# Mamba selective-scan block followed by layer-normed SwiGLU feed-forward

A Trainium2 kernel in raw Bass, and a series of changes to it. Each change is traced through the code, then its result is given.

The rows are cut into `NCH` chunks of `T` = 512 tokens, and every compute engine walks each chunk in 64 beats, one per pair of state n and channel block m. For each beat gpsimd multiplies `du` by the spread B row into `dbu`, scalar forms the decay by an `Exp`, and vector runs `tensor_tensor_scan` into one half of `h`; gpsimd then saves each state's last column, or zeros where a sequence ends, to `carry` for the next chunk. The tensor engine runs the projections, turns the states so that vector can sum them in `acc`, and runs the convolution as matmuls of `taps` with four shifted copies of `xin`, which DMAs lay out in `xs`. The output projection, both norms and the SwiGLU of earlier chunks, along with the front of the chunk after, are fitted between these beats. All order across engines comes from counted semaphores such as `h_ready`, `dbu_ready`, `carry_saved`, `kp_ready` and `nmr_ready`.

## The inputs

The reference program's inputs, by name, type and shape:

~~~text
L0_attn_x: float32 [4, 2048, 256]
L0_attn_W_in: float32 [256, 1024]
L0_attn_conv_w: float32 [512, 4]
L0_attn_conv_b: float32 [512]
L0_attn_W_x: float32 [512, 48]
L0_attn_W_dt: float32 [16, 512]
L0_attn_b_dt: float32 [512]
L0_attn_A_log: float32 [512, 16]
L0_attn_D: float32 [512]
L0_attn_W_out: float32 [512, 256]
L0_ffn_w_gate: int32 [768, 256]
L0_ffn_w_up: int32 [768, 256]
L0_ffn_w_down: int32 [256, 768]
~~~

## The kernel

This version passes the check below. Parts that the changes do not touch are left out, as marked.

~~~python
from contextlib import ExitStack
import numpy as np
import concourse.bass as bass
from concourse import mybir
F32 = mybir.dt.float32
F32R = mybir.dt.float32r
F16 = mybir.dt.float16
I32 = mybir.dt.int32
ALU = mybir.AluOpType
ACT = mybir.ActivationFunctionType
P = 128
T = 512
TT = T // P
KCONV = 4
HALO = KCONV - 1
LN_EPS = 1e-5
W_SCALE = 1.0 / 127.0
EXP_SET = "natural_log_exp_and_others"
SILU_SET = "silu_and_others"
FILL_AT = {"xin0": (-1, -1), "xin1": (0, 0), "xin2": (2, 3), "yt0": (4,), "yt1": (5,), "yt2": (5,), "conv0": (7,),
           "xin3": (8, 9), "yt3": (8,), "conv1": (11,), "o0": (13, 13, 14, 14), "o1": (14, 14, 14, 14),
           "o2": (16, 16, 16, 16), "o3": (16, 16, 17, 17), "conv2": (17,), "res0": (19, 19), "conv3": (21,),
# ... lines 23 to 28 left out
FILLS = list(FILL_AT)
FRONT = ("xin", "conv", "res", "dtb", "ct", "dt")
F_FILLS = [name for name in FILLS if name.rstrip("0123456789") in FRONT]
K_FILLS = [name for name in FILLS if name not in F_FILLS]
NF, NK = len(F_FILLS), len(K_FILLS)
F_AT = {name: n for n, name in enumerate(F_FILLS)}
K_AT = {name: n for n, name in enumerate(K_FILLS)}
FILL_BANKS, HT_BANKS = 3, 3
TURN_AT = (0, 0, 1, 2)
READ_AT = {"xin0": 2, "xin1": 4, "xin2": 6, "yt0": 7, "yt1": 7, "yt2": 7, "conv0": 10, "xin3": 13, "yt3": 9,
# ... lines 39 to 43 left out
BEAT = {"gate y": [10, 13, 13, 13], "times u": [49, 52, 55, 63], "first sum": [7, 8, 9, 10], "x1 low": [31, 31],
        "mean": [18, 62], "rstd": [20, 64], "shift": [22, 66], "norm": [24, 68], "silu uz": 33, "silu gate": 39}
FIRST_FILLS = ["xin0", "xin1", "xin2", "xin3", "conv0", "res0", "conv1", "res1", "conv2", "res2", "conv3", "res3",
               "dtb", "dt0", "dt1", "dt2", "dt3", "ct"]
FIRST_AT = {name: n for n, name in enumerate(FIRST_FILLS)}
FIRST_BANKS = FILL_BANKS + HT_BANKS
assert sorted(FIRST_FILLS) == sorted(F_FILLS)
assert len(FIRST_FILLS) % FIRST_BANKS == 0
STORE_AT = max(BEAT["norm"][1] + 1 - 64, 0)
AHEAD = 2
SILUS = sorted(BEAT[name] for name in ("silu uz", "silu gate"))
SAVE_AT = 3
assert all(b - a > AHEAD + 1 for a, b in zip(SILUS, SILUS[1:]))
def due(names, beat):
    return [name for name in names if READ_AT[name] == beat]
def tiles_due(kind, beat):
    return [n for n, at in enumerate(BEAT[kind]) if at == beat]
def mamba_swiglu(nc, x, x_t, w_in, conv_w, conv_b, w_x, w_dt, b_dt, a_log, d_skip, w_out, w_gate_t, w_up_t,
                 w_down_t, out):
    rows, DM = x.shape
    DI = w_out.shape[0]
    NS = a_log.shape[1]
    R = w_dt.shape[0]
    HID = w_down_t.shape[0]
    SEQ = 2048
    NCH = rows // T
    PER_SEQ = SEQ // T
    KK, DB, HB = DM // P, DI // P, HID // P
    NH = NS * DB
    NSUM = (NS - 1) * TT
    NHT = NS * TT
    PIECE = 2
    NB = NS // PIECE
    assert conv_w.shape == (P, DI // (P // KCONV))
    assert PER_SEQ == 4
    assert NH == NHT and DB == TT == 4 and KK == 2 and HB == 6 and NS == 16 and R == 16
    XB, XC = 32, 64
    XD = XC + NS
    GROUP = P // KCONV
    GROUPS = P // GROUP
    DBU = 4
# ... lines 85 to 87 left out
    b_rows = nc.dram_tensor("b_rows", [NS, T], F32, kind="Internal").ap()
    with ExitStack() as ctx:
        def sb(name, shape, dt=F32):
            return ctx.enter_context(nc.sbuf_tensor(name, shape, dt))
        def bank(name):
            return ctx.enter_context(nc.psum_tensor(name, [P, T], F32))
        def sem(name):
            return ctx.enter_context(nc.semaphore(name))
# ... lines 96 to 106 left out
        d_s = sb("d_s", [P, DB])
        taps = sb("taps", [P, DB, GROUPS, GROUP])
        eye = sb("eye", [P, GROUP])
        ident = sb("ident", [P, P])
        eps_s = sb("eps_s", [P, 1])
        xt_s = sb("xt_s", [P, KK, T])
        xin = sb("xin", [P, DB, HALO + T + HALO])
        xs = sb("xs", [P, GROUPS, T])
        u = sb("u", [P, 2, DB, T])
# ... lines 116 to 140 left out
        taps_ready, a_exp, a_ready, w_ready = sem("taps_ready"), sem("a_exp"), sem("a_ready"), sem("w_ready")
        da_ready, dbu_ready, h_ready = sem("da_ready"), sem("dbu_ready"), sem("h_ready")
        ht_ready, acc_begun, acc_done = sem("ht_ready"), sem("acc_begun"), sem("acc_done")
        carry_saved, zeros_set = sem("carry_saved"), sem("zeros_set")
        first_loaded = [sem(f"first_loaded{m}") for m in range(DB)]
        eye_ready, xs_loaded = sem("eye_ready"), sem("xs_loaded")
        xt_loaded, fp_ready, xin_ready = sem("xt_loaded"), sem("fp_ready"), sem("xin_ready")
        res_raw, conv_raw, u_ready, z_ready = sem("res_raw"), sem("conv_raw"), sem("u_ready"), sem("z_ready")
# ... lines 149 to 157 left out
        res2_done, mean_ready, sq_done = sem("res2_done"), sem("mean_ready"), sem("sq_done")
        rstd_step, nmr_ready, x1_ready = sem("rstd_step"), sem("nmr_ready"), sem("x1_ready")
        o_ready, out_stored = sem("o_ready"), sem("out_stored")
        block = ctx.enter_context(nc.Block())
        def integers(n):
            return acc[:, n, :, :].rearrange("p t d -> p (t d)")[:, 0:KK * HID].rearrange("p (k n) -> p k n", k=KK)
        def high16(k):
            return kb[:, HB - KK + k, :].bitcast(F16)[:, 0:T]
        squares = kb[:, HB - 1, :].bitcast(mybir.dt.bfloat16).rearrange("p (t d) -> p t d", t=TT)
        def xt_place(c):
            return kb[:, 0:KK, :] if isinstance(c, int) and c == 1 else xt_s[:, :, :]
        def tap_rows(c, m, rows):
            if isinstance(c, int) and c == 0 and m:
                return (h[rows, 0, :, 0:T], h[rows, 1, :, 0:T], dbu[rows, :, :])[m - 1]
            return xs[rows, :, :]
        def after(eng, semaphore, value):
            if not isinstance(value, int) or value > 0:
                eng.wait_ge(semaphore, value)
        def fill_bank(name):
            return fill_banks[FILLS.index(name) % FILL_BANKS]
        def front_bank(c, name):
            if isinstance(c, int) and c == 0:
                return (fill_banks + ht)[FIRST_AT[name] % FIRST_BANKS]
            return fill_bank(name)
        def front_filled(c, name):
            if isinstance(c, int) and c == 0:
                return FIRST_AT[name] + 1
            return c * NF + (F_AT[name] + 1)
        def ahead(beat):
            for start in SILUS:
                if start < beat <= start + AHEAD:
                    return beat - start - 1
            return None
        def times_u(eng, unit, c, par, m):
            if m == 0:
                eng.wait_ge(u_ready, c + 1)
            d = delta[:, par, m, :]
            eng.wait_ge(relu_ready, c * DB + m + 1)
            eng.wait_ge(softplus_step, (c * DB + m + 1) * 3)
            unit.tensor_tensor(d, d, du[:, par, m, :], ALU.add).then_inc(delta_ready, 1)
            eng.wait_ge(delta_ready, c * DB + m + 1)
            unit.tensor_tensor(du[:, par, m, :], d, u[:, par, m, :], ALU.mult).then_inc(du_ready, 1)
        def steps(eng, step):
            step(0, 0, None)
            step(1, 1, None)
            with eng.Fori(0, (NCH - 4) // 2) as j:
                step(2 * j + 2, 0, j)
                step(2 * j + 3, 1, j)
            step(NCH - 2, 0, None)
            step(NCH - 1, 1, None)
        @block.sync
        def _(sp):
            def load_xt(c):
                sp.dma_start(xt_place(c), xt_v[:, :, bass.ds(c * T, T)]).then_inc(xt_loaded, 16)
            def tokens(flat, start):
                return flat[bass.ds(start, T * DM)].rearrange("(t p d) -> p t d", p=P, t=TT)
            def load_x(c, par):
                sp.dma_start(xr[:, par, :, :], tokens(x_flat, c * (T * DM))).then_inc(xr_loaded[par], 16)
            def store(c, par):
                sp.wait_ge(o_ready, TT * (c + 1))
                sp.dma_start(tokens(out_flat, c * (T * DM)), xr[:, par, :, :]).then_inc(out_stored, 16)
            def shift_xin(c, m):
                if m == 0 or isinstance(c, int) and c == 0:
                    sp.wait_ge(xin_ready, c * (DB + 1) + (m + 2))
                else:
                    sp.wait_ge(fp_ready, c * NF + (F_AT[f"conv{m - 1}"] + 1))
                for k in range(KCONV):
                    sp.dma_start(tap_rows(c, m, slice(k, P, KCONV)), xin[:, m, k:k + T])\
                        .then_inc(first_loaded[m] if isinstance(c, int) and c == 0 else xs_loaded, 16)
            def write_b(c):
                for half in range(2):
                    after(sp, b_loaded[half], 8 * NB * c)
                after(sp, xd_ready, 2 * c + 2)
                sp.dma_start(b_rows, xd[XB:XB + NS, :]).then_inc(b_written, 16)
            def spread_b(c, p, later=0):
                if p == 0:
                    after(sp, b_written, c * 16 + 16 * (later + 1))
                    if later:
                        after(sp, dbu_ready, (c * 8 + (NB - 1)) * (NH // 8))
                else:
                    after(sp, dbu_ready, c * NH + (later * NH + (p - 1) * PIECE * DB))
                sp.dma_start(brep[:, p % 2, :, :],
                             b_rows[p * PIECE:(p + 1) * PIECE, :].partition_broadcast(P))\
                    .then_inc(b_loaded[p % 2], 16)
            load_xt(0)
            w_in_v = w_in.rearrange("(k p) n -> p k n", p=P)
            sp.dma_start(win_s[:, :, 0:DI], w_in_v[:, :, 0:DI]).then_inc(win_loaded, 16)
            sp.dma_start(convw_s[:, :, :], conv_w.rearrange("p (m g) -> p m g", m=DB)).then_inc(conv_loaded, 16)
            sp.dma_start(convb_s[:, :], conv_b).then_inc(conv_loaded, 16)
# ... lines 247 to 266 left out
            SP_ORDER = [kind for _, kind in sorted(
                [(PIECE * DB * (p - 1), ("b", p)) for p in range(2, NB)]
                + [(NH - PIECE * DB + PIECE * DB * p, ("next b", p)) for p in range(2)]
                + [(max(READ_AT[f"xin{m}"] - 1, FILL_AT[f"conv{m - 1}"][-1] + 1 if m else 0), ("xin", m))
                   for m in range(DB)]
                + [(STORE_AT, ("store", 0)), (STORE_AT + 6, ("load x", 0))]
                + [(max(FILL_AT["xin3"][-1], FILL_AT["res3"][-1]) + 1, ("xt", 0)),
                   (max(READ_AT["dtb"], PIECE * DB * (NB - 2) + 1), ("write b", 0))])]
            def step(i, par, j):
                first, last = [isinstance(i, int) and i == c for c in (0, NCH - 1)]
                for kind, n in SP_ORDER:
                    if kind == "b":
                        spread_b(i, n)
                    elif kind == "next b" and not last:
                        spread_b(i, n, 1)
                    elif kind == "xin" and not last:
                        shift_xin(i + 1, n)
                    elif kind == "write b" and not last:
                        write_b(i + 1)
                    elif kind == "store" and not (isinstance(i, int) and i < 2):
                        store(i - 2, par)
                    elif kind == "load x" and not (isinstance(i, int) and i < 2):
                        sp.wait_ge(out_stored, 16 * (i - 1))
                        load_x(i, par)
                    elif kind == "xt" and not (isinstance(i, int) and i + 2 >= NCH):
                        after(sp, fp_ready, (i + 1) * NF + max(F_AT[name] for name in ("xin3", "res3")) + 1)
                        load_xt(i + 2)
# ... lines 294 to 303 left out
        def _(pe):
            taken = {}
            for m in range(4):
                taken[f"xin{m}"] = (xin_ready, DB + 1, m + 2)
                taken[f"conv{m}"] = (conv_raw, DB, m + 1)
                taken[f"res{m}"] = (res_raw, DB, m + 1)
# ... lines 310 to 320 left out
            def wait_bank(i, name):
                if isinstance(i, int) and i == -1:
                    if FIRST_AT[name] >= FIRST_BANKS:
                        s, _, count = taken[FIRST_FILLS[FIRST_AT[name] - FIRST_BANKS]]
                        pe.wait_ge(s, count)
                    return
                n, back_by, seen = FILLS.index(name), 0, False
                while True:
                    n -= FILL_BANKS
                    if n < 0:
                        n = max(k for k in range(len(FILLS)) if (k - n) % FILL_BANKS == 0)
                        back_by += 1
                        if isinstance(i, int) and i - back_by < -1:
                            return
                    front = FILLS[n] in F_FILLS
                    later = (1 if front else -1) - back_by
# ... lines 337 to 340 left out
                    if front or not back_by:
                        return
                    seen = True
            def in_proj(c, name, m, k):
                if k == 0:
                    pe.wait_ge(xt_loaded, 16 * (c + 1))
                    wait_bank(c - 1, name)
                mm = nc.tensor.matmul(front_bank(c, name)[:, :], win_s[:, k, m * P:(m + 1) * P], xt_place(c)[:, k, :],
                                      start=(k == 0), stop=(k == KK - 1))
                if k == KK - 1:
                    mm.then_inc(fp_ready, 1)
            def conv(c, name, m):
                if isinstance(c, int) and c == 0:
                    pe.wait_ge(first_loaded[m], 16 * KCONV)
                else:
                    if m + 1 < DB:
                        pe.wait_ge(xin_ready, c * (DB + 1) + (m + 3))
                    pe.wait_ge(xs_loaded, 16 * KCONV * DB * (c - 1) + 16 * KCONV * (m + 1))
                wait_bank(c - 1, name)
                for g in range(GROUPS):
                    mm = nc.tensor.matmul(front_bank(c, name)[g * GROUP:(g + 1) * GROUP, :], taps[:, m, g, :],
                                          tap_rows(c, m, slice(0, P))[:, g, :], start=True, stop=True)
                mm.then_inc(fp_ready, 1)
            def dt_b(c, par, m):
                if m == 0:
                    pe.wait_ge(u_ready, c + 1)
                    wait_bank(c - 1, "dtb")
                mm = nc.tensor.matmul(front_bank(c, "dtb")[0:XD, :], wx_s[:, m, :], u[:, par, m, :],
                                      start=(m == 0), stop=(m == DB - 1))
                if m == DB - 1:
                    mm.then_inc(fp_ready, 1)
            def turn_c(c):
                pe.wait_ge(xd_ready, 2 * c + 2)
                wait_bank(c - 1, "ct")
                for t in range(TT):
                    mm = nc.tensor.matmul(front_bank(c, "ct")[:, t * NS:(t + 1) * NS], xd[XC:XC + NS, t * P:(t + 1) * P],
                                          ident[XC:XC + NS, XC:XC + NS], start=True, stop=True)
                mm.then_inc(fp_ready, 1)
            def dt_proj(c, name, m):
                pe.wait_ge(xd_ready, 2 * c + 2)
                wait_bank(c - 1, name)
                nc.tensor.matmul(front_bank(c, name)[:, :], wdt_s[:, m * P:(m + 1) * P], xd[0:R + 1, :],
                                 start=True, stop=True).then_inc(fp_ready, 1)
            def turn_sum(c, name, par, m):
                pe.wait_ge(acc_done, (c + 1) * NSUM)
                wait_bank(c + 1, name)
                for t in range(TT):
                    mm = nc.tensor.transpose(fill_bank(name)[:, t * P:(t + 1) * P],
                                             acc[:, par, t, m * P:(m + 1) * P], ident[:, :])
                mm.then_inc(kp_ready, 1)
            def out_proj(c, name, t, m):
                if m == 0:
                    pe.wait_ge(y_ready, (c + 1) * DB)
                    wait_bank(c + 1, name)
                mm = nc.tensor.matmul(fill_bank(name)[:, 0:DM], kb[:, m, t * P:(t + 1) * P], wout_s[:, m, :],
                                      start=(m == 0), stop=(m == DB - 1))
                if m == DB - 1:
                    mm.then_inc(kp_ready, 1)
            def turn_x1(c, name, par, k):
                pe.wait_ge(x1_ready, (c + 1) * TT)
                wait_bank(c + 1, name)
                for t in range(TT):
                    mm = nc.tensor.transpose(fill_bank(name)[:, t * P:(t + 1) * P],
                                             xr[:, par, t, k * P:(k + 1) * P], ident[:, :])
                mm.then_inc(kp_ready, 1)
            def hidden(c, name, w, n, k):
                if k == 0:
                    pe.wait_ge(high_ready, (c + 1) * KK)
                    pe.wait_ge(low_ready, (c + 1) * KK)
                    wait_bank(c + 1, name)
                for half in range(2):
                    mm = nc.tensor.matmul(fill_bank(name)[:, :], w[:, k, n * P:(n + 1) * P], x1t[:, half, k, :],
                                          start=(k == 0 and half == 0), stop=(k == KK - 1 and half == 1))
                if k == KK - 1:
                    mm.then_inc(kp_ready, 1)
            def down(c, name, t, n):
                if n == 0:
                    pe.wait_ge(hid_ready, (c + 1) * HB)
                    wait_bank(c + 1, name)
                mm = nc.tensor.matmul(fill_bank(name)[:, 0:DM], kb[:, n, t * P:(t + 1) * P], wd_s[:, n, :],
                                      start=(n == 0), stop=(n == HB - 1))
                if n == HB - 1:
                    mm.then_inc(kp_ready, 1)
            def fill_ahead(i, beat):
                for m in range(DB):
                    for k, at in enumerate(FILL_AT[f"xin{m}"]):
                        if at == beat - NH:
                            in_proj(i + 2, f"xin{m}", m, k)
# ... lines 429 to 460 left out
            def turn(i, q):
                n, t = q // TT, q % TT
                pe.wait_ge(h_ready, i * NH + (n + 1) * DB)
                before = ht_before(q)
                if 0 <= before < TT:
                    pe.wait_ge(acc_begun, i * TT + before + 1)
                else:
                    after(pe, acc_done, i * NSUM + (before if before < 0 else before - TT) + 1)
                for m in range(DB):
                    mm = nc.tensor.transpose(ht[q % HT_BANKS][:, m * P:(m + 1) * P],
                                             h[:, n % 2, m, t * P:(t + 1) * P], ident[:, :])
                mm.then_inc(ht_ready, 1)
            def ht_before(q):
                return q - HT_BANKS if q >= HT_BANKS else max(p for p in range(NHT) if (p - q) % HT_BANKS == 0) - NHT
            def turns(i, beat):
                n = beat // TT - 1
                for t in range(TT):
                    if TURN_AT[t] == beat % TT:
                        turn(i - 1 if n < 0 else i, (NS - 1 if n < 0 else n) * TT + t)
# ... lines 480 to 505 left out
            def step(i, par, j):
                first, last = [isinstance(i, int) and i == c for c in (0, NCH - 1)]
                for beat in range(NH):
                    if not first or beat >= DB:
                        turns(i, beat)
                    fill(i, 1 - par, beat, not last, not first)
                    if not (isinstance(i, int) and i + 2 >= NCH):
                        fill_ahead(i, beat)
# ... lines 514 to 519 left out
        def _(act):
            def copy(dst, src):
                return nc.scalar.activation(dst, src, ACT.Copy)
            def front(c, par, beat, j):
                if beat == 0:
                    start = T + HALO * ((j + 1) % 2) if j is not None and par == 0 else T
                    after(act, xin_ready, c * (DB + 1))
                    copy(xin[:, :, 0:HALO], xin[:, :, bass.ds(start, HALO)]).then_inc(xin_ready, 1)
                read_front(c, par, due(F_FILLS, beat))
            def read_front(c, par, names):
                for name in names:
# ... lines 531 to 533 left out
                    if name[:3] == "xin":
                        act.wait_ge(xin_ready, c * (DB + 1) + 1)
                        copy(xin[:, m, HALO:HALO + T], b[:, :]).then_inc(xin_ready, 1)
                    elif name[:3] == "res":
                        after(act, y_ready, (c - 2) * DB + m + 1)
# ... lines 539 to 559 left out
            def silu_uz(c, par):
                nc.scalar.preload_act_table_set(SILU_SET)
                act.wait_ge(conv_raw, (c + 1) * DB)
                nc.scalar.activation(u[:, par, :, :], u[:, par, :, :], ACT.Silu).then_inc(u_ready, 1)
                act.wait_ge(res_raw, (c + 1) * DB)
                nc.scalar.activation(z[:, par, :, :], z[:, par, :, :], ACT.Silu).then_inc(z_ready, 1)
                nc.scalar.preload_act_table_set(EXP_SET)
            def silu_g(c):
                nc.scalar.preload_act_table_set(SILU_SET)
                act.wait_ge(gate_raw, (c + 1) * HB)
                nc.scalar.activation(kb[:, :, :], kb[:, :, :], ACT.Silu).then_inc(gate_ready, 1)
                nc.scalar.preload_act_table_set(EXP_SET)
            def minus_mean(c, which):
                act.wait_ge((res1_done, res2_done)[which], (c + which + 1) * TT)
                if which:
                    act.wait_ge(nmr_ready, 2 * c + 1)
                elif isinstance(c, int):
                    after(act, nmr_ready, 2 * c)
                nc.scalar.activation(neg_mean[:, :], row_sum[:, which, :], ACT.Copy, scale=-1.0 / DM)\
                    .then_inc(mean_ready, 1)
# ... lines 580 to 593 left out
            def normalise(c, par, which, done):
                act.wait_ge(nmr_ready, 2 * c + which + 1)
                for t in range(TT):
                    nc.scalar.activation(xr[:, par, t, :], xr[:, par, t, :], ACT.Identity, bias=nmr[:, t:t + 1],
                                         scale=rstd[:, t:t + 1]).then_inc(done, 1)
# ... lines 599 to 616 left out
            def tile_norm(c, par, which, t):
# ... lines 618 to 629 left out
                nc.scalar.activation(rstd[:, t:t + 1], rstd[:, t:t + 1], ACT.Exp, scale=-0.5).then_inc(rstd_step, 1)
                act.wait_ge(nmr_ready, 2 * c + k + 1)
                nc.scalar.activation(xr[:, par, t, :], xr[:, par, t, :], ACT.Identity, bias=nmr[:, t:t + 1],
                                     scale=rstd[:, t:t + 1]).then_inc((x1_ready, o_ready)[which], 1)
            def norms(c, par, beat):
                for which in tiles_due("mean", beat):
                    minus_mean(c, which)
                for which in tiles_due("rstd", beat):
                    reciprocal_std(c, par, which)
                for which in tiles_due("norm", beat):
                    normalise(c, par, which, (x1_ready, o_ready)[which])
            def exp(i, par, beat):
# ... lines 642 to 649 left out
                else:
                    dst = da_ahead[:, slot, :]
                    window = SILUS.index(beat - slot - 1)
                    used = (SILUS[window - 1] - (0 if window else NH)) + 1 + slot
                after(act, h_ready, i * NH + used + 1)
                nc.scalar.activation(dst[:, :], delta[:, par, m, :], ACT.Exp, scale=a_s[:, m, n:n + 1])\
                    .then_inc(da_ready, 1)
            def begin_sum(i, par, q):
                act.wait_ge(ct_ready, i + 1)
                act.wait_ge(ht_ready, i * NHT + q + 1)
                nc.scalar.activation(acc[:, par, q, :], ht[q % HT_BANKS][:, :], ACT.Copy, scale=ct[:, par, q, 0:1])\
                    .then_inc(acc_begun, 1)
            nc.scalar.preload_act_table_set(SILU_SET)
            act.wait_ge(conv_loaded, 32)
            act.wait_ge(tiles_set, 5)
            copy(xin[:, :, 0:HALO], xin[:, :, T:T + HALO]).then_inc(xin_ready, 1)
            read_front(0, 0, FIRST_FILLS[:FIRST_AT["conv3"] + 1])
            act.wait_ge(conv_raw, DB)
# ... lines 668 to 676 left out
            def step(i, par, j):
                first, last = [isinstance(i, int) and i == c for c in (0, NCH - 1)]
                for beat in range(NH):
                    if ahead(beat) is None:
                        exp(i, par, beat)
                    for t in tiles_due("first sum", beat):
                        begin_sum(i, par, t)
                    if not (isinstance(i, int) and i < 2):
                        norms(i - 2, par, NH + beat)
                    if not first:
                        back(i - 1, 1 - par, beat)
                    if not last:
                        front(i + 1, 1 - par, beat, j)
                    if beat in SILUS:
                        for b in range(beat + 1, beat + 1 + AHEAD):
                            exp(i, par, b)
                    if beat == BEAT["silu uz"] and not last:
                        silu_uz(i + 1, 1 - par)
                    if beat == BEAT["silu gate"] and not first:
                        silu_g(i - 1)
            steps(act, step)
            for beat in range(NH):
                if beat == READ_AT["gate0"]:
                    nc.scalar.preload_act_table_set(SILU_SET)
                norms(NCH - 2, NCH % 2, NH + beat)
                back(NCH - 1, (NCH - 1) % 2, beat)
                if beat == READ_AT["gate5"]:
                    nc.scalar.preload_act_table_set(EXP_SET)
        @block.gpsimd
        def _(pool):
            nc.gpsimd.memset(ident[:, :], 0.0).then_inc(ident_zero, 1)
            pool.wait_ge(ident_zero, 1)
            nc.gpsimd.affine_select(out=ident[:, :], in_=ident[:, :], compare_op=ALU.not_equal, fill=1.0, base=0,
                                    pattern=[[-1, P]], channel_multiplier=1).then_inc(ident_ready, 1)
            def gate_y(c, par, m):
                if m == 0:
                    pool.wait_ge(z_ready, c + 1)
                pool.wait_ge(skip_done, c * DB + m + 1)
                nc.gpsimd.tensor_tensor(kb[:, m, :], kb[:, m, :], z[:, par, m, :], ALU.mult).then_inc(y_ready, 1)
            def times_b(i, par, beat):
                n, m = beat // DB, beat % DB
                if n == 0:
                    pool.wait_ge(du_ready, i * DB + m + 1)
                if n % PIECE == 0 and m == 0:
                    piece = n // PIECE
                    pool.wait_ge(b_loaded[piece % 2], 8 * NB * i + 16 * (piece // 2 + 1))
                after(pool, h_ready, i * NH + beat + 1 - DBU)
                nc.gpsimd.tensor_tensor(dbu[:, beat % DBU, :], du[:, par, m, :],
                                        brep[:, n // PIECE % 2, n % PIECE, :], ALU.mult).then_inc(dbu_ready, 1)
            def shift(c, which):
                pool.wait_ge(mean_ready, 2 * c + which + 1)
                pool.wait_ge(rstd_step, 2 * (2 * c + which + 1))
                nc.gpsimd.tensor_tensor(nmr[:, :], neg_mean[:, :], rstd[:, :], ALU.mult).then_inc(nmr_ready, 1)
            def save_carry(i, n, ends):
                start = T - 1 + ends
                nc.gpsimd.tensor_copy(carry[:, n, :], h[:, n % 2, :, bass.ds(start, 1)].rearrange("p m o -> p (m o)"))\
                    .then_inc(carry_saved, 1)
            def step(i, par, j):
                first, last = [isinstance(i, int) and i == c for c in (0, NCH - 1)]
                if j is None:
                    ends, ended = [int(c % PER_SEQ == PER_SEQ - 1) for c in (i, i - 1)]
                else:
                    ends, ended = ((j + 1) % 2, 0) if par else (0, j % 2)
                for beat in range(NH):
                    times_b(i, par, beat)
                    n = beat // DB - 1
                    if beat % DB == SAVE_AT and n >= 0:
                        save_carry(i, n, ends)
                    elif beat == SAVE_AT and not first:
                        save_carry(i - 1, NS - 1, ended)
                    for which in [] if first else tiles_due("shift", beat):
                        shift(i - 1, which)
                    for which in [] if isinstance(i, int) and i < 2 else tiles_due("shift", NH + beat):
                        shift(i - 2, which)
                    for m in [] if first else tiles_due("gate y", beat):
                        gate_y(i - 1, 1 - par, m)
                    for m in [] if last else tiles_due("times u", beat):
                        times_u(pool, nc.gpsimd, i + 1, 1 - par, m)
            nc.gpsimd.memset(h[:, :, :, T:T + 1], 0.0).then_inc(zeros_set, 1)
            pool.wait_ge(zeros_set, 1)
            steps(pool, step)
            for beat in range(NH):
                for which in tiles_due("shift", NH + beat):
                    shift(NCH - 2, which)
        @block.vector
        def _(dve):
            def residual(c, par, name, which):
                n, t = K_AT[name], int(name[-1])
                dve.wait_ge(kp_ready, c * NK + n + 1)
                nc.vector.scalar_tensor_tensor(out=xr[:, par, t, :], in0=fill_bank(name)[:, 0:DM], scalar=1.0,
                                               in1=xr[:, par, t, :], op0=ALU.mult, op1=ALU.add,
                                               accum_out=row_sum[:, which, t:t + 1])\
                    .then_inc((res1_done, res2_done)[which], 1)
            def back(c, par, beat):
                alone = isinstance(c, int) and c == NCH - 1
                for name in due(K_FILLS, beat):
                    n, m = K_AT[name], int(name[-1])
                    if name[:2] == "yt":
                        dve.wait_ge(kp_ready, c * NK + n + 1)
                        nc.vector.scalar_tensor_tensor(out=kb[:, m, :], in0=u[:, par, m, :], scalar=d_s[:, m:m + 1],
                                                       in1=fill_bank(name)[:, :], op0=ALU.mult, op1=ALU.add)\
                            .then_inc(skip_done, 1)
                        if alone:
                            dve.wait_ge(z_ready, c + 1)
                            dve.wait_ge(skip_done, c * DB + m + 1)
                            nc.vector.tensor_tensor(kb[:, m, :], kb[:, m, :], z[:, par, m, :], ALU.mult)\
                                .then_inc(y_ready, 1)
                    elif name[:2] == "up":
# ... lines 785 to 788 left out
                        dve.wait_ge(kp_ready, c * NK + n + 1)
                        nc.vector.scalar_tensor_tensor(out=kb[:, m, :], in0=fill_bank(name)[:, :], scalar=W_SCALE,
                                                       in1=kb[:, m, :], op0=ALU.mult, op1=ALU.mult)\
                            .then_inc(hid_ready, 1)
                    elif name[0] == "o":
                        if m == 0:
                            dve.wait_ge(xr_loaded[par], 8 * (c - par) + 16)
                        residual(c, par, name, 0)
                        if alone:
                            tile_shift(c, 0, m)
                    elif name[:4] == "down":
                        residual(c, par, name, 1)
                        if alone:
                            tile_shift(c, 1, m)
                for k in tiles_due("x1 low", beat):
                    dve.wait_ge(high_cut, c * KK + k + 1)
                    nc.vector.tensor_tensor(x1t[:, 1, k, :], fill_bank(f"x1t{k}")[:, :], high16(k), ALU.subtract)\
                        .then_inc(low_ready, 1)
            def tile_shift(c, which, t):
                k = which * TT + t
                dve.wait_ge((res1_done, res2_done)[which], (c + which) * TT + t + 1)
                dve.wait_ge(nmr_ready, 2 * c + (TT if which else 0))
                nc.vector.tensor_scalar(neg_mean[:, t:t + 1], row_sum[:, which, t:t + 1], -1.0 / DM, None, ALU.mult)\
                    .then_inc(mean_ready, 1)
                dve.wait_ge(rstd_step, 2 * (2 * c + k + 1))
                nc.vector.scalar_tensor_tensor(out=nmr[:, t:t + 1], in0=neg_mean[:, t:t + 1], scalar=1.0,
                                               in1=rstd[:, t:t + 1], op0=ALU.mult, op1=ALU.mult)\
                    .then_inc(nmr_ready, 1)
            def scan(i, beat):
                n, m = beat // DB, beat % DB
                slot = ahead(beat)
                dve.wait_ge(da_ready, i * NH + beat + 1)
                dve.wait_ge(dbu_ready, i * NH + beat + 1)
                after(dve, ht_ready, i * NHT + (n - 1) * TT)
                after(dve, carry_saved, i * NS + n - 1)
                nc.vector.tensor_tensor_scan(h[:, n % 2, m, 0:T], da[beat % 2][:, :] if slot is None
                                             else da_ahead[:, slot, :], dbu[:, beat % DBU, :],
                                             carry[:, n, m:m + 1], ALU.mult, ALU.add).then_inc(h_ready, 1)
            def sum_states(i, par, q):
                n, t = q // TT, q % TT
                if n == 0:
                    return
                dve.wait_ge(ht_ready, i * NHT + q + 1)
                if n == 1:
                    dve.wait_ge(acc_begun, i * TT + t + 1)
                else:
                    dve.wait_ge(acc_done, i * NSUM + q - 2 * TT + 1)
                nc.vector.scalar_tensor_tensor(out=acc[:, par, t, :], in0=ht[q % HT_BANKS][:, :],
                                               scalar=ct[:, par, t, n:n + 1], in1=acc[:, par, t, :],
                                               op0=ALU.mult, op1=ALU.add).then_inc(acc_done, 1)
            nc.vector.memset(carry[:, :, :], 0.0).then_inc(tiles_set, 1)
            nc.vector.memset(xin[:, :, T:T + 2 * HALO], 0.0).then_inc(tiles_set, 1)
            nc.vector.memset(wx_s[:, :, R:XB], 0.0).then_inc(tiles_set, 1)
            nc.vector.memset(wx_s[:, :, XB + NS:XC], 0.0).then_inc(tiles_set, 1)
            nc.vector.memset(ones_row[:, :], 0.0).then_inc(ones_set, 1)
            dve.wait_ge(ones_set, 1)
            nc.vector.memset(ones_row[0:XB, :], 1.0).then_inc(ones_set, 1)
            dve.wait_ge(ones_set, 2)
            nc.vector.memset(ones_row[0:R, :], 0.0).then_inc(ones_set, 1)
            dve.wait_ge(ones_set, 3)
            nc.vector.memset(eps_s[:, :], LN_EPS).then_inc(tiles_set, 1)
            nc.vector.memset(row_sum[:, :, :], 0.0).then_inc(res2_done, TT)
            dve.wait_ge(res2_done, TT)
            dve.wait_ge(tiles_set, 5)
            dve.wait_ge(ident_ready, 1)
            dve.wait_ge(conv_loaded, 32)
            nc.vector.tensor_reduce(eye[:, :], ident[:, :].rearrange("p (j k) -> p j k", k=KCONV), mybir.AxisListType.X,
                                    ALU.add).then_inc(eye_ready, 1)
            dve.wait_ge(eye_ready, 1)
            for m in range(DB):
                for g in range(GROUPS):
                    nc.vector.tensor_scalar(taps[:, m, g, :], eye[:, :], convw_s[:, m, g:g + 1], None, ALU.mult)\
                        .then_inc(taps_ready, 1)
            dve.wait_ge(w_loaded, 16 * 4)
            for n, w in enumerate((wg_s, wu_s)):
                nc.vector.tensor_copy(w[:, :, :], integers(n).bitcast(I32)).then_inc(w_ready, 1)
            nc.vector.tensor_scalar(wd_s[:, :, :], wd_s[:, :, :].bitcast(I32), W_SCALE, None, ALU.mult)\
                .then_inc(w_ready, 1)
            dve.wait_ge(a_exp, 1)
            nc.vector.tensor_scalar(a_s[:, :, :], a_s[:, :, :], -1.0, None, ALU.mult).then_inc(a_ready, 1)
            for m in range(DB):
                times_u(dve, nc.vector, 0, 0, m)
            def step(i, par, j):
                first = isinstance(i, int) and i == 0
                for beat in range(NH):
                    scan(i, beat)
                    if beat > DB:
                        sum_states(i, par, beat - DB - 1)
                    elif not first:
                        sum_states(i - 1, 1 - par, NHT - DB - 1 + beat)
                    if not first:
                        back(i - 1, 1 - par, beat)
            steps(dve, step)
            for q in range(NHT - DB - 1, NHT):
                sum_states(NCH - 1, (NCH - 1) % 2, q)
            for beat in range(NH):
                back(NCH - 1, (NCH - 1) % 2, beat)
def groups_apart(w):
    xin, res = w[:, :w.shape[1] // 2], w[:, w.shape[1] // 2:]
    xin = xin.reshape(w.shape[0], -1, KCONV, P // KCONV).swapaxes(2, 3).reshape(xin.shape)
    return np.concatenate([xin, res], axis=1)
def taps_first(w):
    group = P // KCONV
    return w.reshape(-1, group, KCONV).transpose(1, 2, 0).reshape(P, -1)
def kernel(L0_attn_x, L0_attn_W_in, L0_attn_conv_w, L0_attn_conv_b, L0_attn_W_x, L0_attn_W_dt, L0_attn_b_dt,
           L0_attn_A_log, L0_attn_D, L0_attn_W_out, L0_ffn_w_gate, L0_ffn_w_up, L0_ffn_w_down):
    import numpy as np
    import concourse.bacc as bacc
    from concourse import mybir as mb
    from concourse.bass_utils import run_bass_kernel_spmd
    x = np.ascontiguousarray(L0_attn_x)
    rows = x.reshape(-1, x.shape[-1])
    arrays = {
        "x": rows, "x_t": np.ascontiguousarray(rows.T),
        "w_in": groups_apart(np.asarray(L0_attn_W_in)), "conv_w": taps_first(np.asarray(L0_attn_conv_w)),
        "conv_b": np.asarray(L0_attn_conv_b).reshape(-1, P).T, "w_x": L0_attn_W_x,
        "w_dt": L0_attn_W_dt, "b_dt": L0_attn_b_dt, "a_log": L0_attn_A_log,
        "d_skip": np.asarray(L0_attn_D).reshape(-1, P).T, "w_out": L0_attn_W_out,
        "w_gate_t": np.asarray(L0_ffn_w_gate).T, "w_up_t": np.asarray(L0_ffn_w_up).T,
        "w_down_t": np.asarray(L0_ffn_w_down).T,
    }
    arrays = {name: np.ascontiguousarray(a) for name, a in arrays.items()}
    nc = bacc.Bacc("TRN2", target_bir_lowering=False, num_devices=1)
    args = [nc.dram_tensor(name, a.shape, mb.dt.from_np(a.dtype), kind="ExternalInput").ap()
            for name, a in arrays.items()]
    out = nc.dram_tensor("out", rows.shape, mb.dt.from_np(rows.dtype), kind="ExternalOutput").ap()
    mamba_swiglu(nc, *args, out)
    result = run_bass_kernel_spmd(nc, [arrays], core_ids=[0])
    return result.results[0]["out"].reshape(x.shape)
~~~

## The check

Each version is built for the chip and then run in the instruction-level simulator with its race detector on. The run must end, and the outputs must be finite and agree with the reference within bounds. A version can fail by a data race (a PSUM bank conflict among them), a semaphore race, a deadlock, NaN or inf, wrong values, a read of memory that it has not written, or a refusal by the build. The simulator fills memory that was never written with NaN and refuses most reads of bytes that still belong to an earlier tile.

## Change 1, to the kernel above

~~~diff
--- before.py
+++ after.py
@@ -222,7 +222,7 @@
                 else:
                     sp.wait_ge(fp_ready, c * NF + (F_AT[f"conv{m - 1}"] + 1))
                 for k in range(KCONV):
-                    sp.dma_start(tap_rows(c, m, slice(k, P, KCONV)), xin[:, m, k:k + T])\
+                    sp.dma_start(tap_rows(c, m, slice(k * GROUP, (k + 1) * GROUP)), xin[:, m, k:k + T])\
                         .then_inc(first_loaded[m] if isinstance(c, int) and c == 0 else xs_loaded, 16)
             def write_b(c):
                 for half in range(2):
@@ -729,6 +729,7 @@
                 nc.gpsimd.tensor_tensor(nmr[:, :], neg_mean[:, :], rstd[:, :], ALU.mult).then_inc(nmr_ready, 1)
             def save_carry(i, n, ends):
                 start = T - 1 + ends
+                pool.wait_ge(h_ready, i * NH + (n + 1) * DB)
                 nc.gpsimd.tensor_copy(carry[:, n, :], h[:, n % 2, :, bass.ds(start, 1)].rearrange("p m o -> p (m o)"))\
                     .then_inc(carry_saved, 1)
             def step(i, par, j):
@@ -807,7 +808,8 @@
             def tile_shift(c, which, t):
                 k = which * TT + t
                 dve.wait_ge((res1_done, res2_done)[which], (c + which) * TT + t + 1)
-                dve.wait_ge(nmr_ready, 2 * c + (TT if which else 0))
+                if which:
+                    dve.wait_ge(nmr_ready, 2 * c + TT)
                 nc.vector.tensor_scalar(neg_mean[:, t:t + 1], row_sum[:, which, t:t + 1], -1.0 / DM, None, ALU.mult)\
                     .then_inc(mean_ready, 1)
                 dve.wait_ge(rstd_step, 2 * (2 * c + k + 1))
@@ -852,9 +854,10 @@
             dve.wait_ge(tiles_set, 5)
             dve.wait_ge(ident_ready, 1)
             dve.wait_ge(conv_loaded, 32)
-            nc.vector.tensor_reduce(eye[:, :], ident[:, :].rearrange("p (j k) -> p j k", k=KCONV), mybir.AxisListType.X,
-                                    ALU.add).then_inc(eye_ready, 1)
-            dve.wait_ge(eye_ready, 1)
+            for k in range(KCONV):
+                rows = slice(k * GROUP, (k + 1) * GROUP)
+                nc.vector.tensor_copy(eye[rows, :], ident[rows, rows]).then_inc(eye_ready, 1)
+            dve.wait_ge(eye_ready, KCONV)
             for m in range(DB):
                 for g in range(GROUPS):
                     nc.vector.tensor_scalar(taps[:, m, g, :], eye[:, :], convw_s[:, m, g:g + 1], None, ALU.mult)\
@@ -889,7 +892,7 @@
     return np.concatenate([xin, res], axis=1)
 def taps_first(w):
     group = P // KCONV
-    return w.reshape(-1, group, KCONV).transpose(1, 2, 0).reshape(P, -1)
+    return w.reshape(-1, group, KCONV).transpose(2, 1, 0).reshape(P, -1)
 def kernel(L0_attn_x, L0_attn_W_in, L0_attn_conv_w, L0_attn_conv_b, L0_attn_W_x, L0_attn_W_dt, L0_attn_b_dt,
            L0_attn_A_log, L0_attn_D, L0_attn_W_out, L0_ffn_w_gate, L0_ffn_w_up, L0_ffn_w_down):
     import numpy as np
~~~

The change stores convolution taps in contiguous blocks of `GROUP` partitions, adds an `h_ready` wait to `save_carry`, and makes `tile_shift` wait on `nmr_ready` only when `which` is nonzero. Two things are to be checked: whether `shift_xin`, `eye` and `taps_first` give each tap and channel the same partition, and whether the last gpsimd `shift` has read `neg_mean` before `tile_shift` overwrites it.

For tap k the DMA in `shift_xin` fills rows 32k to 32k + 31, and source partition 4j + g lands in row 32k + j, group g. The four copies put the one of `eye` row 32k + j in column j, and `transpose(2, 1, 0)` stores tap k of channel j in row 32k + j. The three layouts agree.

The last gpsimd `shift` is `shift(NCH - 2, 1)`: its beat 66 falls in the loop after `steps(pool, step)`. It reads all four columns of `neg_mean`. The writer is `tile_shift(NCH - 1, 0, 0)`, whose `tensor_scalar` overwrites `neg_mean[:, 0:1]`.

With `which` 0 that write waits only on `res1_done`, which vector's own `residual` raises. The `out_proj` behind it waits on `y_ready`, which vector also raises for this last chunk. The latest gpsimd increment that vector has waited for is the `dbu_ready` of beat 63. On gpsimd's queue `save_carry` and then the `shift` stand after that `times_b`, so the write can overtake the read: a data race on `neg_mean`.

Verdict: it fails with a data race.

Result: the version failed with a data race.

~~~text
RaceCondition: Single-core race (core 0)
WRITE(neg_mean) without proper synchronization with prior op READ(neg_mean) which is Pool instruction #1497, but this WRITE is only synchronized with Pool instructions through #1495.
Prior Instruction I-8718 :  PL TensorTensor wait:S[rstd_step]>=60 out=[dt.float32@nmr_set:[[4, 128], [1, 4]]] in=[dt.float32@neg_mean_set:[[4, 128], [1, 4]], dt.float32@rstd_set:[[4, 128], [1, 4]]] op=AluOpType.mult  update:S[nmr_ready]++1
[cut]
~~~

## Change 2, to the kernel above

~~~diff
--- before.py
+++ after.py
@@ -222,7 +222,7 @@
                 else:
                     sp.wait_ge(fp_ready, c * NF + (F_AT[f"conv{m - 1}"] + 1))
                 for k in range(KCONV):
-                    sp.dma_start(tap_rows(c, m, slice(k, P, KCONV)), xin[:, m, k:k + T])\
+                    sp.dma_start(tap_rows(c, m, slice(k * GROUP, (k + 1) * GROUP)), xin[:, m, k:k + T])\
                         .then_inc(first_loaded[m] if isinstance(c, int) and c == 0 else xs_loaded, 16)
             def write_b(c):
                 for half in range(2):
@@ -852,9 +852,10 @@
             dve.wait_ge(tiles_set, 5)
             dve.wait_ge(ident_ready, 1)
             dve.wait_ge(conv_loaded, 32)
-            nc.vector.tensor_reduce(eye[:, :], ident[:, :].rearrange("p (j k) -> p j k", k=KCONV), mybir.AxisListType.X,
-                                    ALU.add).then_inc(eye_ready, 1)
-            dve.wait_ge(eye_ready, 1)
+            for k in range(KCONV):
+                rows = slice(k * GROUP, (k + 1) * GROUP)
+                nc.vector.tensor_copy(eye[rows, :], ident[rows, rows]).then_inc(eye_ready, 1)
+            dve.wait_ge(eye_ready, KCONV)
             for m in range(DB):
                 for g in range(GROUPS):
                     nc.vector.tensor_scalar(taps[:, m, g, :], eye[:, :], convw_s[:, m, g:g + 1], None, ALU.mult)\
@@ -889,7 +890,7 @@
     return np.concatenate([xin, res], axis=1)
 def taps_first(w):
     group = P // KCONV
-    return w.reshape(-1, group, KCONV).transpose(1, 2, 0).reshape(P, -1)
+    return w.reshape(-1, group, KCONV).transpose(2, 1, 0).reshape(P, -1)
 def kernel(L0_attn_x, L0_attn_W_in, L0_attn_conv_w, L0_attn_conv_b, L0_attn_W_x, L0_attn_W_dt, L0_attn_b_dt,
            L0_attn_A_log, L0_attn_D, L0_attn_W_out, L0_ffn_w_gate, L0_ffn_w_up, L0_ffn_w_down):
     import numpy as np
~~~

The change moves the convolution taps from interleaved partitions to contiguous blocks of `GROUP` partitions, in the `shift_xin` DMAs, in `eye` and in `taps_first`. Two things are to be checked: whether the rows of `xs`, `eye` and `convw_s` stand for the same tap and channel on every partition, and whether all of `eye` is written before the `taps` are built, given the wait on `eye_ready`.

`groups_apart` places channel 32g + j of a block at `xin` partition 4j + g. The DMA walks 128 source partitions into 32 rows of four groups, so tap k of that channel lands in row 32k + j, group g. `ident[rows, rows]` is a 32 by 32 identity, so `eye[32k + j, q]` is one only at q = j. `taps_first` reshapes to (block, j, k), and `transpose(2, 1, 0)` followed by the reshape gives row 32k + j, column 4m + g. Each row of `xs`, `eye` and `convw_s` thus means the same tap and channel, and the matmul sums the four taps into output partition 32g + j.

The copies start after `dve.wait_ge(ident_ready, 1)`. Four copies cover partitions 0 to 127 and each adds one to `eye_ready`; `dve.wait_ge(eye_ready, KCONV)` asks for four. The Trainium skill's VectorE page says that program order alone does not make a same-engine read-after-write safe, and this wait supplies the order before the first `taps` product.

Verdict: it passes the check.

Result: the version passed the check.

## Change 3, to the kernel above

~~~diff
--- before.py
+++ after.py
@@ -729,6 +729,7 @@
                 nc.gpsimd.tensor_tensor(nmr[:, :], neg_mean[:, :], rstd[:, :], ALU.mult).then_inc(nmr_ready, 1)
             def save_carry(i, n, ends):
                 start = T - 1 + ends
+                pool.wait_ge(h_ready, i * NH + (n + 1) * DB)
                 nc.gpsimd.tensor_copy(carry[:, n, :], h[:, n % 2, :, bass.ds(start, 1)].rearrange("p m o -> p (m o)"))\
                     .then_inc(carry_saved, 1)
             def step(i, par, j):
~~~

The change makes `save_carry` on gpsimd wait on `h_ready` before it copies the last column of `h` into `carry`. Two things are to be checked: whether `h_ready` can reach `i * NH + (n + 1) * DB` without a `scan` that needs this `carry_saved` or a later `dbu_ready`, and whether that value covers all `DB` scans that write the copied `h[:, n % 2]`.

On reaching `save_carry(i, n)` gpsimd has already queued `times_b` through beat 4n + 7, worth a `dbu_ready` of 64i + 4n + 8, and earlier saves worth a `carry_saved` of 16i + n. The awaited scans end at beat 4n + 3. They ask for `dbu_ready` up to 64i + 4n + 4 and, by `after(dve, carry_saved, i * NS + n - 1)`, for 16i + n - 1. Both lie below what is queued ahead of the wait. Also, `times_b` at beat 4n + 7 has itself waited for `i * NH + beat + 1 - DBU`, which is 64i + 4n + 4, the very value asked for here. For n = 15 the call falls at beat 3 of the next chunk, and both values are 64(i + 1).

Every `scan` adds one, so 64i + 4(n + 1) counts all scans of states 0 to n. VectorE's queue is strict FIFO, as the Trainium skill's TensorE page states, so the four scans m = 0 to 3 into `h[:, n % 2]` are included.

Verdict: it passes the check.

Result: the version passed the check.

## Change 4, on top of change 2

~~~diff
--- before.py
+++ after.py
@@ -890,7 +890,7 @@
     return np.concatenate([xin, res], axis=1)
 def taps_first(w):
     group = P // KCONV
-    return w.reshape(-1, group, KCONV).transpose(2, 1, 0).reshape(P, -1)
+    return w.reshape(-1, group, KCONV).transpose(1, 2, 0).reshape(P, -1)
 def kernel(L0_attn_x, L0_attn_W_in, L0_attn_conv_w, L0_attn_conv_b, L0_attn_W_x, L0_attn_W_dt, L0_attn_b_dt,
            L0_attn_A_log, L0_attn_D, L0_attn_W_out, L0_ffn_w_gate, L0_ffn_w_up, L0_ffn_w_down):
     import numpy as np
~~~

The change returns the transpose in `taps_first` to `(1, 2, 0)`, leaving the contiguous tap blocks in `shift_xin` and `eye` as they are. Two things are to be checked: whether the column order of `conv_w` still matches `convw_s[:, m, g:g + 1]`, and whether each row of `convw_s` holds the weight of the tap and channel that the same row of `xs` and `eye` carries.

`w.reshape(-1, group, KCONV)` has axes (block, j, k) with 32 channels per block, and the block number is 4m + g. The transpose `(1, 2, 0)` keeps the block axis last, so it becomes the column, and `conv_w.rearrange("p (m g) -> p m g", m=DB)` splits it back. `convw_s[:, m, g:g + 1]` therefore still selects the right block of channels.

The rows now come from (j, k), so row r of `convw_s` holds channel r // 4 and tap r % 4. `shift_xin` still writes tap k to rows 32k to 32k + 31, so row r of `xs` carries tap r // 32 of channel r % 32, and `eye` sends it to output r % 32. The two readings agree only where 4j + k = 32k + j, that is 3j = 31k, which leaves rows 0 and 127 of 128.

Output channel 0 of a group sums rows 0, 32, 64 and 96. Those rows hold the tap 0 weights of channels 0, 8, 16 and 24 in place of the four taps of channel 0. Nearly every convolution output is finite but wrong.

Verdict: it gives wrong values.

Result: the version gave wrong values.

~~~text
output 0 (4, 2048, 256): relative error 8.674e-01 (under 2e-2 is asked for); farthest at (1, 212, 213): 2.803217887878418 for -2.8037397861480713
~~~
